# A change to a kernel

A Trainium2 kernel in raw Bass. Each change is traced through the code before it is run; then its result is given, and at the end why.

## The inputs

From the reference program:

~~~python
kernel_name = 'mk_flamingo_gated_d2_seqx_r4_f5c8e8'
~~~

The reference program's inputs, by name, type and shape:

~~~text
x: float32 [4, 512, 256]
ctx_1024: float32 [4, 512, 256]
mask_BxS2_bk1: bool [4, 512]
mask_SxS2_fk1: float32 [512, 512]
g_xattn: float32 [2]
g_ffn: float32 [2]
L0_xattn_relative_bias: float32 [1, 16, 512, 512]
L0_xattn_Wq: float32 [256, 256]
L0_xattn_bq: float32 [256]
L0_xattn_Wk: float32 [256, 256]
L0_xattn_bk: float32 [256]
L0_xattn_Wv: float32 [256, 256]
L0_xattn_bv: float32 [256]
L0_xattn_Wo: float32 [256, 256]
L0_xattn_bo: float32 [256]
L0_ffn_Wp1: float32 [256, 128]
L0_ffn_bp1: float32 [128]
L0_ffn_Wp2: float32 [128, 8]
L0_ffn_bp2: float32 [8]
L0_ffn_W1: float32 [8, 256, 512]
L0_ffn_b1: float32 [8, 512]
L0_ffn_W2: float32 [8, 512, 256]
L0_ffn_b2: float32 [8, 256]
L0_ffn_Wo: float32 [256, 256]
L0_ffn_bo: float32 [256]
L1_xattn_Wq: float32 [256, 256]
L1_xattn_bq: float32 [256]
L1_xattn_Wk: float32 [256, 256]
L1_xattn_bk: float32 [256]
L1_xattn_Wv: float32 [256, 256]
L1_xattn_bv: float32 [256]
L1_xattn_Wo: float32 [256, 256]
L1_xattn_bo: float32 [256]
L1_ffn_gate_w: float32 [8, 256]
L1_ffn_experts_gate_up: float32 [8, 704, 256]
L1_ffn_experts_down: float32 [8, 256, 352]
L1_ffn_shared_gate_w: float32 [704, 256]
L1_ffn_shared_up_w: float32 [704, 256]
L1_ffn_shared_down_w: float32 [256, 704]
L1_ffn_shared_expert_gate_w: float32 [1, 256]
~~~

## The kernel

This version passes the check below. Parts that the changes do not touch are left out, as marked.

~~~python
from contextlib import ExitStack
import concourse.bass as bass
from concourse import mybir
ALU = mybir.AluOpType
ACT = mybir.ActivationFunctionType
F32 = mybir.dt.float32
# ... lines 7 to 12 stand in the diff
N = B * S
DC = D // P
TT = N // P
QT = S // P
E0, F0, NAV = 8, 512, 128
E1, I1, SI = 8, 352, 704
# ... lines 19 to 22 left out
NEG = -1.0e30
MASK_C = -1000000000.0
# ... lines 25 to 30 stand in the diff
    stats_done, mv_done, var_ready = sem(tag + "stats_done"), sem(tag + "mv_done"), sem(tag + "var_ready")
    std_ready, rstd_ready = sem(tag + "std_ready"), sem(tag + "rstd_ready")
# ... lines 33 to 35 left out
    with nc.Block() as block:
        @block.vector
        def _(dve):
# ... lines 39 to 46 left out
            nc.vector.tensor_scalar(sb.rstd[:, :], sb.mv[:, :, 1], EPS, None, ALU.add).then_inc(var_ready, 1)
# ... lines 48 to 58 left out
        def _(act):
            act.wait_ge(var_ready, 1)
            nc.scalar.activation(sb.std[:, :], sb.rstd[:, :], ACT.Sqrt).then_inc(std_ready, 1)
            for g in range(G):
                act.wait_ge(turned, 2 * g + 2)
                nc.scalar.activation(sb.xT[:, 1, g * S:(g + 1) * S], sb.ps[:, (2 * g + 1) % 8, :],
                                     ACT.Copy).then_inc(copied_act, 1)
# ... lines 66 to 135 left out
        def _(pool):
            for n in range(NT):
                pool.wait_ge(mid_done, n + 1)
                nc.gpsimd.tensor_tensor(sb.parts[:, n % 2, 2, :], sb.rest[:, n % 2, :], sb.parts[:, n % 2, 1, :],
                                        ALU.subtract).then_inc(low_done, 1)
        @block.sync
        def _(sp):
            for n in range(NT):
                which, mo, b = place(n)
                sp.wait_ge(low_done, n + 1)
                sp.dma_start(dram.qk[which, :, mo * P:(mo + 1) * P, b * S:(b + 1) * S].rearrange("s p t -> p s t"),
                             sb.parts[:, n % 2, :, :]).then_inc(stored[n % 2], 16)
            for i in range(2):
                sp.wait_ge(stored[i], 16 * (NT // 2))
def attention_phase(nc, sem, sb, at, dram, bias_dram, tag):
    per_head_bias = bias_dram is not None
    K = KS + 1 if per_head_bias else KS
    LOADS = 2 * len(Q_PARTS) + (1 if per_head_bias else 0)
# ... lines 154 to 157 left out
    exp_done = sem(tag + "exp_done")
# ... lines 159 to 165 left out
    out_done = sem(tag + "out_done")
# ... lines 167 to 175 left out
    def before(hg, b):
        return (hg, b - 1) if b else (hg - 1, B - 1)
    def slot(b, j):
# ... lines 179 to 202 left out
            def body(hg, first, last):
                for b in range(1, B):
                    load_qk(hg, b)
                if not last:
                    load_qk(hg + 1, 0)
                    for j in range(HG if per_head_bias else 0):
                        sp.wait_ge(biased, hg * 64 + 4 * (M - HG + j) + 4 + 2)
                        load_bias(hg + 1, j)
# ... lines 211 to 367 left out
        def _(pool):
            pool.nop().then_inc(turned, 8)
            pool.nop().then_inc(av_done, 2)
            pool.nop().then_inc(out_turned, 1)
            def body(hg, first, last):
                for b in range(B):
                    pool.wait_ge(av_done, hg * B + b + 1)
                    src = sb.v[:, b * QT:(b + 1) * QT, :].rearrange("p t (g f) -> p g t f", g=GROUPS)
                    nc.gpsimd.tensor_copy(
                        at.vq[:, b % 2, :, :, 0:DH],
                        src[:, bass.ds(hg, 1), :, :].rearrange("p g t (j d) -> p (g t) j d", j=HG)).then_inc(v_ready, 1)
            groups(pool, body)
def output_phase(nc, sem, sb, w, tag):
    turned, copied, copied_act = sem(tag + "turned"), sem(tag + "copied"), sem(tag + "copied_act")
    bias_added, proj_done, added = sem(tag + "bias_added"), sem(tag + "proj_done"), sem(tag + "added")
    G = TT // 4
    with nc.Block() as block:
# ... lines 385 to 408 left out
        def _(act):
            for g in range(G):
                act.wait_ge(turned, 2 * g + 2)
                nc.scalar.activation(sb.xT[:, 1, g * S:(g + 1) * S], sb.ps[:, 2 * (g % 2) + 1, :],
                                     ACT.Copy).then_inc(copied_act, 1)
        @block.gpsimd
        def _(pool):
            for v in range(TT // 2):
                nc.gpsimd.tensor_tensor(sb.x[:, 2 * v:2 * v + 2, :], sb.x[:, 2 * v:2 * v + 2, :],
                                        w.bo[:, :].unsqueeze(1).to_broadcast([P, 2, D]),
                                        ALU.add).then_inc(bias_added, 1)
        @block.vector
        def _(dve):
# ... lines 422 to 424 left out
            for v in range(TT // 2):
                dve.wait_ge(bias_added, v + 1)
                dve.wait_ge(proj_done, v + 1)
                xs = sb.x[:, 2 * v:2 * v + 2, :].rearrange("p a d -> p (a d)")
                nc.vector.scalar_tensor_tensor(xs, sb.ps[:, 4 + v % 4, :], w.gate, xs,
                                               ALU.mult, ALU.add).then_inc(added, 1)
def routed_ffn_phase(nc, sem, sb, f, args, tag):
    r1_done, r1_kept, r2_done = sem(tag + "r1_done"), sem(tag + "r1_kept"), sem(tag + "r2_done")
    logits_kept, top_done, idx_done = sem(tag + "logits_kept"), sem(tag + "top_done"), sem(tag + "idx_done")
    loaded = [sem(tag + f"loaded{i}") for i in range(2)]
    up_done, gelu_done, down_done = sem(tag + "up_done"), sem(tag + "gelu_done"), sem(tag + "down_done")
    down_kept, out_done, added = sem(tag + "down_kept"), sem(tag + "out_done"), sem(tag + "added")
    hid_added = sem(tag + "hid_added")
    FC = F0 // P
    with nc.Block() as block:
# ... lines 440 to 493 left out
        def _(dve):
# ... lines 495 to 500 left out
            for b in range(B):
# ... lines 502 to 507 left out
                for v in range(2):
# ... lines 509 to 511 left out
                    xs = sb.x[:, t:t + 2, :].rearrange("p a d -> p (a d)")
# ... lines 513 to 515 left out
        def _(pool):
            for v in range(TT // 2):
                xs, hs = sb.x[:, 2 * v:2 * v + 2, :], f.gh[:, v % 2, :, :]
# ... lines 519 to 522 left out
                nc.gpsimd.tensor_scalar(hs, sb.tok[:, 2 * v:2 * v + 2, :], f.gate, None, ALU.mult).then_inc(f.scaled, 1)
                pool.wait_ge(f.scaled, v + 1)
                pool.wait_ge(hid_added, 2 * v + 1)
                nc.gpsimd.tensor_tensor(xs, xs, hs, ALU.add).then_inc(hid_added, 1)
        @block.sync
        def _(sp):
            sp.wait_ge(idx_done, 1)
            for b in range(B):
                e = sp.value_load(f.idx[b:b + 1, 0:1], min_val=0, max_val=E0 - 1)
                if b >= 2:
                    sp.wait_ge(down_done, DC * (b - 1))
                    sp.wait_ge(down_kept, DC * (b - 1))
                s = loaded[b % 2]
                sp.dma_start(f.w1[:, b % 2, :, :], args["L0_ffn_W1"][bass.ds(e, 1), :, :].rearrange(
                    "e (c p) f -> (e p) c f", p=P)).then_inc(s, 16)
                sp.dma_start(f.w2[:, b % 2, :, :], args["L0_ffn_W2"][bass.ds(e, 1), :, :].rearrange(
                    "e (c p) f -> (e p) c f", p=P)).then_inc(s, 16)
                sp.dma_start(f.b1[:, b % 2, :], args["L0_ffn_b1"][bass.ds(e, 1), :, :].rearrange(
# ... lines 541 to 706 stand in the diff
    ctx = ExitStack()
    with ctx:
        names = [0]
        layer_sems, used = [ctx.enter_context(ExitStack())], []
        def sem(name):
            used.append(layer_sems[0].enter_context(nc.semaphore(name)))
            return used[-1]
# ... lines 714 to 718 left out
        def dram(name, shape, dt):
            return nc.dram_tensor(name, shape, dt, kind="Internal").ap()
        sb, buf = Names(), buffers(ctx)
        sb.x = buf("x", [P, TT, D], F32)
        sb.tok = buf("tok", [P, TT, D], F32)
        sb.xT = buf("xT", [P, DC, N], F32)
        sb.ident = buf("ident", [P, P], F32)
        sb.stats = buf("stats", [P, TT, 6], F32)
        sb.mv = buf("mv", [P, TT, 2], F32)
        sb.std = buf("std", [P, TT], F32)
        sb.rstd = buf("rstd", [P, TT], F32)
# ... lines 730 to 740 stand in the diff
            with ExitStack() as mem:
                aw, buf = Names(), buffers(mem)
                aw.o = buf("o", [P, DC, D], F32)
                aw.bo = buf("bo", [P, D], F32)
                sb.v = buf("v", [P, TT, D], F32)
                with ExitStack() as pm:
# ... lines 747 to 758 left out
                    loads_phase(nc, sem, sb, aw, a, layer, x_loaded, scratch, t)
                    layernorm_phase(nc, sem, sb, x_loaded if layer == 0 else None, f"n{layer}_")
                    s2 = Names()
                    s2.qk = scratch.qk[layer]
                    projection_phase(nc, sem, sb, aw, s2, f"p{layer}_")
                with ExitStack() as am:
# ... lines 765 to 769 left out
                    p01 = buf("p", [P, 2, QT, S], F32)
                    t.p = [p01[:, i, :, :] for i in range(2)] + [
                        sb.xT[:, i, :].rearrange("p (t k) -> p t k", t=QT) for i in range(2)]
                    t.pT = buf("pT", [P, HG + 2, QT, S], F32)
                    t.vq = buf("vq", [P, 2, QT, HG, VW], F32)
                    t.oT = buf("oT", [P, S], F32)
                    t.nmax = buf("nmax", [P, 4, QT], F32)
# ... lines 777 to 782 stand in the diff
            with ExitStack() as fm:
                if layer == 0:
# ... lines 785 to 802 left out
                    f.gate, f.gate03, f.scaled = sb.gates[:, 2:3], sb.gate03[:, 0:1], sem("hid_scaled")
# ... lines 804 to 806 left out
                    with nc.Block() as block:
                        @block.sync
                        def _(sp):
                            for s in used:
                                sp.sem_clear(s)
                    layer_sems[0].close()
                    layer_sems[0] = ctx.enter_context(ExitStack())
# ... lines 814 to 833 stand in the diff
                        def _(sp):
# ... lines 835 to 847 stand in the diff
    mask_kept, mask_stored = sem(L + "mask_kept"), sem(L + "mask_stored")
    consts = sem(L + "consts")
    with nc.Block() as block:
        @block.sync
        def _(sp):
            n = 0
            if layer == 0:
                sp.dma_start(sb.rawg[:, 0:2], a["g_xattn"].partition_broadcast(P)).then_inc(loaded, 16)
                sp.dma_start(sb.rawg[:, 2:4], a["g_ffn"].partition_broadcast(P)).then_inc(loaded, 16)
                sp.dma_start(t.m8[:, :], a["keymask"]).then_inc(loaded, 16)
# ... lines 858 to 861 left out
            for dst, src in ((w.qk[:, 0, :, :], a[L + "Wq"]), (w.qk[:, 1, :, :], a[L + "Wk"]),
                             (w.v[:, :, :], a[L + "Wv"]), (w.o[:, :, :], a[L + "Wo"])):
                sp.dma_start(dst, src.rearrange("(c p) n -> p c n", p=P)).then_inc(loaded, 16)
            sp.dma_start(w.bqk[:, 0, :], a[L + "bq"]).then_inc(loaded, 16)
# ... lines 866 to 877 left out
        def _(dve):
            dve.wait_ge(ready, 1)
            nc.vector.tensor_scalar(w.bqk[:, 0, :], w.bqk[:, 0, :], SCALE, None, ALU.mult)
            if layer == 0:
                nc.vector.tensor_scalar(t.mf[:, :], t.m8[:, :].bitcast(U8), 1.0, -NEG, ALU.subtract, ALU.mult).then_inc(mask_kept, 1)
# ... lines 883 to 891 left out
        def _(act):
            if layer == 0:
                act.wait_ge(ready, 1)
                nc.scalar.activation(sb.gates[:, :], sb.rawg[:, :], ACT.Tanh).then_inc(ready2, 1)
        @block.gpsimd
        def _(pool):
            if layer == 0:
                nc.gpsimd.memset(sb.ident[:, :], 0.0).then_inc(consts, 1)
# ... lines 900 to 907 stand in the diff
        @block.gpsimd
        def _(pool):
            nc.gpsimd.memset(at.vq[:, :, :, :, :], 0.0).then_inc(cleared, 1)
            pool.wait_ge(cleared, 1)
            nc.gpsimd.memset(at.vq[:, :, :, :, DH:DH + 1], 1.0).then_inc(cleared, 1)
            if layer == 0:
                pool.wait_ge(cleared, 2)
                nc.gpsimd.memset(at.qs[KS:KS + 1, :, :, :], 1.0)
        if layer == 1:
            @block.sync
            def _(sp):
                sp.dma_start(at.bias[:, 0, :, :], a["mask"].rearrange("(t p) k -> p t k", p=P)).then_inc(loaded, 16)
            @block.vector
            def _(dve):
                dve.wait_ge(loaded, 16)
                nc.vector.tensor_scalar(at.bias[:, 0, :, :], at.bias[:, 0, :, :], MASK_C, None, ALU.mult)
def routed_loads(nc, sem, sb, f, a):
    loaded, ready = sem("rl_loaded"), sem("rl_ready")
# ... lines 926 to 937 left out
        def _(dve):
            dve.wait_ge(ready, 1)
            nc.vector.tensor_scalar(f.bo[:, :], f.bo[:, :], sb.gate03[:, 0:1], None, ALU.mult)
def kernel(**inputs):
# ... lines 942 to 946 left out
    gate, up = i["L1_ffn_shared_gate_w"], i["L1_ffn_shared_up_w"]
    down = i["L1_ffn_shared_down_w"]
    gate_up = _np.concatenate([i["L1_ffn_experts_gate_up"]] + [
# ... lines 950 to 973 left out
    arrays, args = {}, {}
    for name, v in laid.items():
        v = _np.ascontiguousarray(v)
        arrays[f"in_{name}"] = v
        args[name] = nc.dram_tensor(f"in_{name}", v.shape, _mybir.dt.from_np(v.dtype), kind="ExternalInput").ap()
# ... lines 979 to 982 left out
~~~

## The check

Each version is built for the chip and then run in the instruction-level simulator with its race detector on. The run must end, and the outputs must be finite and agree with the reference within bounds. A version can fail by a data race, a semaphore race, a deadlock, NaN or inf, wrong values, a read of memory that it has not written, or a refusal by the build. The simulator fills memory that was never written with NaN and refuses most reads of bytes that still belong to an earlier tile.

## Change 1, to the kernel above

~~~diff
--- before.py
+++ after.py
@@ -7,6 +7,7 @@
 BF16 = mybir.dt.bfloat16
 U32 = mybir.dt.uint32
 U8 = mybir.dt.uint8
+I32 = mybir.dt.int32
 P = 128
 B, S, D = 4, 512, 256
 H, DH = 16, 16
@@ -25,6 +26,7 @@
 Q_PARTS = [0, 1, 2, 0, 1, 0]
 K_PARTS = [0, 0, 0, 1, 1, 2]
 KS = DH * len(Q_PARTS)
+SLOT_TILES = -(-(2 * TT + E1 - 1) // 4) * 4
 def chunks(n):
     return [(a, min(P, n - a)) for a in range(0, n, P)]
 def layernorm_phase(nc, sem, sb, x_loaded, tag):
@@ -541,166 +543,386 @@
                     "e p c -> (e p) c")).then_inc(s, 16)
                 sp.dma_start(f.b2[:, b % 2, :], args["L0_ffn_b2"][bass.ds(e, 1), :, :].rearrange(
                     "e p c -> (e p) c")).then_inc(s, 16)
-def gating_phase(nc, sem, sb, m, tag):
-    logits_done, top_done, idx_done, idxf_done = (sem(tag + n) for n in ("logits_done", "top_done", "idx_done", "idxf_done"))
-    exp_done, chain, shared_done = sem(tag + "exp_done"), sem(tag + "chain"), sem(tag + "shared_done")
-    E = E1
+def mixture_phase(nc, sem, sb, m, args, scr, zeroed, out):
+    E, IC, ST = E1, chunks(I1), SLOT_TILES
+    UP = B * len(IC)
+    logits_done, logits_kept, exp_done = sem("logits_done"), sem("logits_kept"), sem("scores_exp")
+    shared_gate, hot_ready, ranks_done = sem("shared_gate"), sem("hot_ready"), sem("ranks_done")
+    slots_ready, scattered = sem("slots_ready"), sem("scattered")
+    chain = sem("route_chain")
+    half_loaded = [sem(f"half_loaded{i}") for i in range(2)]
+    experts_loaded = sem("experts_loaded")
+    s_up, s_silu, s_prod = sem("shared_up"), sem("shared_silu"), sem("shared_prod")
+    s_down, x_added = sem("shared_down"), sem("x_added")
+    padded = sem("padded")
+    xg_loaded = [sem(f"xg_loaded{i}") for i in range(4)]
+    x_turned = sem("x_turned")
+    xT_kept = sem("xT_kept")
+    up_done = sem("up_done")
+    silu_done = sem("silu_done")
+    prod_done = sem("prod_done")
+    h_turned = sem("h_turned")
+    hT_kept = sem("hT_kept")
+    down_done = sem("down_done")
+    y_kept = sem("y_kept")
+    y_stored = [sem(f"y_stored{i}") for i in range(4)]
+    y_gathered = [sem(f"y_gathered{i}") for i in range(4)]
+    y_added = sem("y_added")
+    out_done = sem("out_done")
+    def shared_tile(half, b, i):
+        return half * UP + b * len(IC) + i
+    def tiles(eng, body):
+        body(0, True, False)
+        with eng.Fori(1, ST // 4 - 1) as it:
+            body(it, False, False)
+        body(ST // 4 - 1, False, True)
     with nc.Block() as block:
+        @block.sync
+        def _(sp):
+            for half in range(2):
+                sp.dma_start(m.sgu[:, half, :, :], args["gate_up"][E + half].rearrange("(c p) f -> p c f", p=P)
+                             ).then_inc(half_loaded[half], 16)
+                for i, (a, n) in enumerate(IC):
+                    sp.dma_start(m.sdn[0:n, half, i, :], args["down"][E + half, a:a + n, :]
+                                 ).then_inc(half_loaded[half], 16)
+            for e in range(E):
+                sp.dma_start(m.gu[:, e, :, :], args["gate_up"][e].rearrange("(c p) f -> p c f", p=P)
+                             ).then_inc(experts_loaded, 16)
+            for i, (a, n) in enumerate(IC):
+                sp.dma_start(m.dn[0:n, :, i, :], args["down"][0:E, a:a + n, :].rearrange("e p f -> p e f")
+                             ).then_inc(experts_loaded, 16)
+            sp.wait_ge(scattered, 16 * 2 * TT)
+            def body(it, first, last):
+                for u in range(4):
+                    sp.wait_ge(x_turned, it * 4 + (u + 1))
+                    sp.dma_start(m.xg[:, u, :], scr.xs.rearrange("(i u p) d -> i u p d", u=4, p=P)[
+                        bass.ds(it, 1), u, :, :].rearrange("i p d -> (i p) d")).then_inc(xg_loaded[u], 16)
+            tiles(sp, body)
+            for b in range(B):
+                sp.wait_ge(y_added, 2 * QT * (b + 1))
+                sp.dma_start(out[b].rearrange("(t p) d -> p t d", p=P), sb.x[:, b * QT:(b + 1) * QT, :]
+                             ).then_inc(out_done, 16)
+            sp.wait_ge(out_done, 16 * B)
+        @block.gpsimd
+        def _(pool):
+            nc.gpsimd.memset(m.tri[:, 0, :], 1.0).then_inc(padded, 1)
+            pool.wait_ge(padded, 1)
+            nc.gpsimd.memset(m.tri[:, 1, :], 1.0).then_inc(padded, 1)
+            pool.wait_ge(padded, 2)
+            nc.gpsimd.affine_select(out=m.tri[:, 0, :], in_=m.tri[:, 0, :], compare_op=ALU.is_gt, fill=0.0,
+                                    base=0, pattern=[[1, P]], channel_multiplier=-1).then_inc(padded, 1)
+            pool.wait_ge(padded, 3)
+            nc.gpsimd.iota(m.count_i[:, :], pattern=[[1, ST]], base=0, channel_multiplier=0).then_inc(padded, 1)
+            pool.wait_ge(padded, 4)
+            nc.gpsimd.tensor_copy(m.count[:, :], m.count_i[:, :]).then_inc(padded, 1)
+            pool.wait_ge(padded, 5)
+            nc.gpsimd.memset(m.hs[:, :, I1:len(IC) * P], 0.0).then_inc(padded, 1)
+            pool.nop().then_inc(x_turned, 4)
+            for u in range(4):
+                pool.nop().then_inc(y_stored[u], 16)
+            pool.wait_ge(zeroed, 16)
+            pool.wait_ge(slots_ready, 1)
+            for t in range(TT):
+                for c in range(2):
+                    pool.indirect_dma_start(
+                        out=scr.xs, out_offset=bass.IndirectOffsetOnAxis(ap=m.slot[:, c, t:t + 1], axis=0),
+                        in_=sb.tok[:, t, :], in_offset=None).then_inc(scattered, 16)
+            def body(it, first, last):
+                for u in range(4):
+                    pool.wait_ge(y_kept, it * 4 + (u + 1 + 2))
+                    pool.dma_start(scr.ys.rearrange("(i u p) d -> i u p d", u=4, p=P)[
+                        bass.ds(it, 1), u, :, :].rearrange("i p d -> (i p) d"), m.y[:, u, :]).then_inc(y_stored[u], 16)
+            tiles(pool, body)
+            for u in range(4):
+                pool.wait_ge(y_stored[u], 16 * (ST // 4 + 1))
+            for t in range(TT):
+                for c in range(2):
+                    n = 2 * t + c
+                    if n >= 4:
+                        pool.wait_ge(y_added, n - 3)
+                    pool.indirect_dma_start(
+                        out=m.yg[:, n % 4, :], out_offset=None, in_=scr.ys,
+                        in_offset=bass.IndirectOffsetOnAxis(ap=m.slot[:, c, t:t + 1], axis=0)
+                    ).then_inc(y_gathered[n % 4], 16)
         @block.tensor
         def _(pe):
+            pe.nop().then_inc(up_done, 2)
+            pe.nop().then_inc(h_turned, 2)
+            pe.nop().then_inc(down_done, 2)
+            def shared_up(half, b):
+                for i, (a, n) in enumerate(IC):
+                    k = shared_tile(half, b, i)
+                    if k >= 2:
+                        pe.wait_ge(s_prod, k - 1)
+                    for g in range(2):
+                        for c in range(DC):
+                            last = nc.tensor.matmul(sb.ps[0:n, 2 * (k % 2) + g, :],
+                                                    m.sgu[:, half, c, g * I1 + a:g * I1 + a + n],
+                                                    sb.xT[:, c, b * S:(b + 1) * S], start=(c == 0), stop=(c == DC - 1))
+                    last.then_inc(s_up, 1)
+            def shared_down(half, b):
+                pe.wait_ge(s_prod, half * UP + (b + 1) * len(IC))
+                for q in range(QT):
+                    d = half * TT + b * QT + q
+                    if d >= 2:
+                        pe.wait_ge(x_added, d - 1)
+                    for i, (a, n) in enumerate(IC):
+                        last = nc.tensor.matmul(sb.ps[:, 4 + q % 2, 0:D], m.h[0:n, b % 2, i, q * P:(q + 1) * P],
+                                                m.sdn[0:n, half, i, :], start=(i == 0), stop=(i == len(IC) - 1))
+                    last.then_inc(s_down, 1)
             for t in range(TT):
                 for c in range(DC):
-                    last = nc.tensor.matmul(sb.ps[:, 0, t * 16:t * 16 + E + 1], sb.xT[:, c, t * P:(t + 1) * P],
+                    last = nc.tensor.matmul(sb.ps[:, 7, t * 16:t * 16 + E + 1], sb.xT[:, c, t * P:(t + 1) * P],
                                             m.gw[:, c, :], start=(c == 0), stop=(c == DC - 1))
             last.then_inc(logits_done, 1)
+            pe.wait_ge(half_loaded[0], 16 * (1 + len(IC)))
+            shared_up(0, 0)
+            shared_up(0, 1)
+            shared_down(0, 0)
+            pe.wait_ge(hot_ready, 1)
+            pe.wait_ge(padded, 3)
+            hot = m.hot[:, 2, :, :].rearrange("p t e -> p (t e)")
+            nc.tensor.matmul(sb.ps[:, 6, 0:TT * E], m.tri[:, 0, :], hot, start=True, stop=True)
+            nc.tensor.matmul(sb.ps[:, 7, 0:TT * E], m.tri[:, 1, :], hot, start=True, stop=True).then_inc(ranks_done, 1)
+            for b in range(2, B):
+                shared_up(0, b)
+                shared_down(0, b - 1)
+            shared_down(0, B - 1)
+            def turn_x(it, u):
+                pe.wait_ge(xg_loaded[u % 4], (it + (u // 4 + 1)) * 16)
+                pe.wait_ge(xT_kept, it * 4 + (u + 1))
+                for c in range(DC):
+                    last = nc.tensor.transpose(sb.ps[:, 4, c * P:(c + 1) * P], m.xg[:, u % 4, c * P:(c + 1) * P],
+                                               sb.ident[:, :])
+                last.then_inc(x_turned, 1)
+            def up(it, u, e):
+                pe.wait_ge(xT_kept, it * 4 + (u + 2))
+                pe.wait_ge(prod_done, it * 4 + (u + 1))
+                for g in range(2):
+                    for c in range(DC):
+                        last = nc.tensor.matmul(
+                            sb.ps[:, 2 * (u % 2) + g, 0:I1], m.xgT[:, u % 2, c, :],
+                            m.gu[:, bass.ds(e, 1), c, g * I1:(g + 1) * I1].rearrange("p e f -> p (e f)"),
+                            start=(c == 0), stop=(c == DC - 1))
+                last.then_inc(up_done, 1)
+            def turn_h(it, u):
+                pe.wait_ge(prod_done, it * 4 + (u + 3))
+                pe.wait_ge(hT_kept, it * 4 + (u + 1))
+                for i in range(len(IC)):
+                    last = nc.tensor.transpose(sb.ps[:, 5, i * P:(i + 1) * P], m.hs[:, u % 2, i * P:(i + 1) * P],
+                                               sb.ident[:, :])
+                last.then_inc(h_turned, 1)
+            def down(it, u, e):
+                pe.wait_ge(hT_kept, it * 4 + (u + 2))
+                pe.wait_ge(y_kept, it * 4 + (u + 1))
+                for i, (a, n) in enumerate(IC):
+                    last = nc.tensor.matmul(sb.ps[:, 6 + u % 2, 0:D], m.hT[0:n, u % 2, i, :],
+                                            m.dn[0:n, bass.ds(e, 1), i, :].rearrange("p e f -> p (e f)"),
+                                            start=(i == 0), stop=(i == len(IC) - 1))
+                last.then_inc(down_done, 1)
+            def expert_of(it, u):
+                col = m.tile_expert[0:1, :].rearrange("p (i u) -> p i u", u=4)[:, bass.ds(it, 1), u]
+                return pe.value_load(col, min_val=0, max_val=E - 1)
+            pe.wait_ge(experts_loaded, 16 * (E + len(IC)))
+            pe.wait_ge(slots_ready, 1)
+            pe.wait_ge(s_prod, UP)
+            pe.wait_ge(x_added, TT)
+            turn_x(0, 0)
+            def body(it, first, last):
+                for u in range(4):
+                    if not (first and u == 0):
+                        turn_h(it, u - 1)
+                    up(it, u, expert_of(it, u))
+                    if not (last and u == 3):
+                        turn_x(it, u + 1)
+                    if not (first and u == 0):
+                        before = (it, u - 1) if u else (it - 1, 3)
+                        down(it, u - 1, expert_of(*before))
+                if last:
+                    turn_h(it, 3)
+                    down(it, 3, expert_of(it, 3))
+            tiles(pe, body)
+            pe.wait_ge(prod_done, ST + 2)
+            pe.wait_ge(hT_kept, ST + 1)
+            pe.wait_ge(half_loaded[1], 16 * (1 + len(IC)))
+            shared_up(1, 0)
+            for b in range(1, B):
+                shared_up(1, b)
+                shared_down(1, b - 1)
+            shared_down(1, B - 1)
+        @block.scalar
+        def _(act):
+            act.nop().then_inc(xT_kept, 1)
+            act.nop().then_inc(hT_kept, 1)
+            act.wait_ge(chain, 1)
+            nc.scalar.activation(m.e[:, :, :], m.e[:, :, :], ACT.Exp).then_inc(exp_done, 1)
+            nc.scalar.activation(m.sw[:, :], m.lg[:, :, E], ACT.Sigmoid).then_inc(shared_gate, 1)
+            def shared_silu(half):
+                for b in range(B):
+                    for i, (a, n) in enumerate(IC):
+                        k = shared_tile(half, b, i)
+                        act.wait_ge(s_up, k + 1)
+                        if k >= 2:
+                            act.wait_ge(s_prod, k - 1)
+                        nc.scalar.activation(m.g[0:n, k % 2, :], sb.ps[0:n, 2 * (k % 2), :],
+                                             ACT.Silu).then_inc(s_silu, 1)
+            def keep_x(it, u):
+                act.wait_ge(x_turned, it * 4 + (u + 1 + 4))
+                act.wait_ge(up_done, it * 4 + (u + 1))
+                nc.scalar.activation(m.xgT[:, u % 2, :, :].rearrange("p c s -> p (c s)"), sb.ps[:, 4, 0:D],
+                                     ACT.Copy).then_inc(xT_kept, 1)
+            def silu(it, u):
+                act.wait_ge(up_done, it * 4 + (u + 1 + 2))
+                nc.scalar.activation(m.gs[:, u % 2, :], sb.ps[:, 2 * (u % 2), 0:I1], ACT.Silu).then_inc(silu_done, 1)
+            def keep_h(it, u):
+                act.wait_ge(h_turned, it * 4 + (u + 1 + 2))
+                act.wait_ge(down_done, it * 4 + (u + 1))
+                nc.scalar.activation(m.hT[:, u % 2, :, :].rearrange("p i s -> p (i s)"),
+                                     sb.ps[:, 5, 0:len(IC) * P], ACT.Copy).then_inc(hT_kept, 1)
+            shared_silu(0)
+            keep_x(0, 0)
+            def body(it, first, last):
+                for u in range(4):
+                    if not (first and u == 0):
+                        keep_h(it, u - 1)
+                    silu(it, u)
+                    if not (last and u == 3):
+                        keep_x(it, u + 1)
+                if last:
+                    keep_h(it, 3)
+            tiles(act, body)
+            shared_silu(1)
         @block.vector
         def _(dve):
-            steps = [0]
+            dve.nop().then_inc(prod_done, 2)
+            dve.nop().then_inc(y_kept, 2)
+            steps, adds = [0], [0]
             def link(ins):
                 steps[0] += 1
                 ins.then_inc(chain, 1)
                 dve.wait_ge(chain, steps[0])
-            lg = sb.ps[:, 0, 0:TT * 16].rearrange("p (t w) -> p t w", w=16)
-            dve.wait_ge(logits_done, 1)
-            for t in range(TT):
-                last = nc.vector.max(m.top[:, t, :], lg[:, t, 0:E])
-            last.then_inc(top_done, 1)
-            dve.wait_ge(top_done, 1)
-            link(nc.vector.tensor_tensor(m.e[:, :, :], lg[:, :, 0:E], m.top[:, :, 0:1].to_broadcast([P, TT, E]),
-                                         ALU.subtract))
-            dve.wait_ge(exp_done, 1)
-            link(nc.vector.tensor_reduce(m.sum[:, :], m.e[:, :, :], mybir.AxisListType.X, ALU.add))
-            link(nc.vector.reciprocal(m.rsum[:, :], m.sum[:, :]))
-            link(nc.vector.tensor_tensor(m.e[:, :, :], m.e[:, :, :], m.rsum[:, :].unsqueeze(2).to_broadcast([P, TT, E]),
-                                         ALU.mult))
-            for t in range(TT):
-                last = nc.vector.max(m.top[:, t, :], m.e[:, t, :])
-            link(last)
-            for t in range(TT):
-                last = nc.vector.max_index(m.idx[:, t, :], m.top[:, t, :], m.e[:, t, :])
-            link(last)
-            link(nc.vector.tensor_copy(m.idxf[:, :, :], m.idx[:, :, :]))
-            iota = m.iota[:, :].unsqueeze(1).to_broadcast([P, TT, E])
-            link(nc.vector.tensor_tensor(m.hot[:, 0, :, :], iota, m.idxf[:, :, 0:1].to_broadcast([P, TT, E]), ALU.is_equal))
-            link(nc.vector.tensor_tensor(m.hot[:, 1, :, :], iota, m.idxf[:, :, 1:2].to_broadcast([P, TT, E]), ALU.is_equal))
-            link(nc.vector.tensor_tensor(m.hot[:, 0, :, :], m.hot[:, 0, :, :], m.hot[:, 1, :, :], ALU.add))
-            link(nc.vector.tensor_tensor(m.e[:, :, :], m.e[:, :, :], m.hot[:, 0, :, :], ALU.mult))
-            link(nc.vector.tensor_scalar(m.w[:, :, 0:E], m.e[:, :, :], m.gate, None, ALU.mult))
-            dve.wait_ge(shared_done, 1)
-            link(nc.vector.tensor_scalar(m.w[:, :, E], m.sw[:, :], m.gate, None, ALU.mult))
-        @block.scalar
-        def _(act):
-            lg = sb.ps[:, 0, 0:TT * 16].rearrange("p (t w) -> p t w", w=16)
-            act.wait_ge(chain, 1)
-            nc.scalar.activation(m.e[:, :, :], m.e[:, :, :], ACT.Exp).then_inc(exp_done, 1)
-            nc.scalar.activation(m.sw[:, :], lg[:, :, E], ACT.Sigmoid).then_inc(shared_done, 1)
-        @block.gpsimd
-        def _(pool):
-            pool.nop().then_inc(idxf_done, 1)
-            pool.nop().then_inc(idx_done, 1)
-def expert_phase(nc, sem, sb, m, args, out, tag):
-    loaded = [sem(tag + f"loaded{i}") for i in range(2)]
-    up_done, silu_done, prod_done = sem(tag + "up_done"), sem(tag + "silu_done"), sem(tag + "prod_done")
-    down_done, added = sem(tag + "down_done"), sem(tag + "added")
-    out_done = sem(tag + "out_done")
-    IC = chunks(I1)
-    NE = E1 + SI // I1
-    UN = len(IC) * B
-    with nc.Block() as block:
-        @block.sync
-        def _(sp):
-            def load(e, par):
-                s = loaded[par]
-                sp.dma_start(m.gu[:, par, :, :], args["gate_up"][bass.ds(e, 1), :, :].rearrange(
-                    "e (c p) f -> (e p) c f", p=P)).then_inc(s, 16)
-                d = args["down"][bass.ds(e, 1), :, :]
+            def by_expert(col):
+                return col.to_broadcast([P, TT, E])
+            def gating():
+                lg = sb.ps[:, 7, 0:TT * 16].rearrange("p (t w) -> p t w", w=16)
+                dve.wait_ge(logits_done, 1)
+                nc.vector.tensor_copy(m.lg[:, :, :], lg[:, :, 0:E + 1]).then_inc(logits_kept, 1)
+                dve.wait_ge(logits_kept, 1)
+                for t in range(TT):
+                    last = nc.vector.max(m.top[:, t, :], m.lg[:, t, 0:E])
+                last.then_inc(logits_kept, 1)
+                dve.wait_ge(logits_kept, 2)
+                link(nc.vector.tensor_tensor(m.e[:, :, :], m.lg[:, :, 0:E], by_expert(m.top[:, :, 0:1]), ALU.subtract))
+                dve.wait_ge(exp_done, 1)
+                link(nc.vector.tensor_reduce(m.sum[:, :], m.e[:, :, :], mybir.AxisListType.X, ALU.add))
+                link(nc.vector.reciprocal(m.rsum[:, :], m.sum[:, :]))
+                link(nc.vector.tensor_tensor(m.e[:, :, :], m.e[:, :, :], by_expert(m.rsum[:, :].unsqueeze(2)), ALU.mult))
+                for t in range(TT):
+                    last = nc.vector.max(m.top[:, t, :], m.e[:, t, :])
+                link(last)
+                for t in range(TT):
+                    last = nc.vector.max_index(m.idx[:, t, :], m.top[:, t, :], m.e[:, t, :])
+                link(last)
+                link(nc.vector.tensor_copy(m.idxf[:, :, :], m.idx[:, :, :]))
+                iota = m.count[:, 0:E].unsqueeze(1).to_broadcast([P, TT, E])
+                dve.wait_ge(padded, 5)
+                for c in range(2):
+                    link(nc.vector.tensor_tensor(m.hot[:, c, :, :], iota, by_expert(m.idxf[:, :, c:c + 1]), ALU.is_equal))
+                nc.vector.tensor_tensor(m.hot[:, 2, :, :], m.hot[:, 0, :, :], m.hot[:, 1, :, :], ALU.add).then_inc(hot_ready, 1)
+                for c in range(2):
+                    link(nc.vector.tensor_tensor(m.sel[:, :, :], m.hot[:, c, :, :], m.e[:, :, :], ALU.mult))
+                    link(nc.vector.tensor_reduce(m.w[:, c, :], m.sel[:, :, :], mybir.AxisListType.X, ALU.add))
+                dve.wait_ge(shared_gate, 1)
+                link(nc.vector.tensor_copy(m.w[:, 2, :], m.sw[:, :]))
+                link(nc.vector.tensor_scalar(m.w[:, :, :], m.w[:, :, :], m.gate, None, ALU.mult))
+            def slots():
+                dve.wait_ge(ranks_done, 1)
+                tile = [P, TT, E]
+                before = sb.ps[:, 6, 0:TT * E].rearrange("p (t e) -> p t e", e=E)
+                link(nc.vector.tensor_copy(m.total[:, :, :], sb.ps[:, 7, 0:TT * E].rearrange("p (t e) -> p t e", e=E)))
+                for e in range(E):
+                    last = nc.vector.tensor_tensor_scan(m.upto[:, :, e], m.tri[:, 1, 0:TT], m.total[:, :, e], 0.0,
+                                                        ALU.mult, ALU.add)
+                link(last)
+                link(nc.vector.tensor_scalar(m.edge[:, :], m.count[:, 0:TT], float(P), None, ALU.mult))
+                link(nc.vector.tensor_tensor(m.above[:, :, :], m.upto[:, TT - 1, :].unsqueeze(2).to_broadcast([P, E, TT]),
+                                             m.edge[:, :].unsqueeze(1).to_broadcast([P, E, TT]), ALU.is_gt))
+                link(nc.vector.tensor_reduce(m.tiles[:, :], m.above[:, :, :], mybir.AxisListType.X, ALU.add))
+                link(nc.vector.tensor_tensor_scan(m.ends[:, :], m.tri[:, 1, 0:E], m.tiles[:, :], 0.0, ALU.mult, ALU.add))
+                link(nc.vector.tensor_tensor(m.starts[:, :], m.ends[:, :], m.tiles[:, :], ALU.subtract))
+                link(nc.vector.tensor_scalar(m.starts[:, :], m.starts[:, :], float(P), None, ALU.mult))
+                link(nc.vector.tensor_tensor(m.upto[:, :, :], m.upto[:, :, :], m.total[:, :, :], ALU.subtract))
+                link(nc.vector.tensor_tensor(m.upto[:, :, :], m.upto[:, :, :], before, ALU.add))
+                link(nc.vector.tensor_tensor(m.upto[:, :, :], m.upto[:, :, :],
+                                             m.starts[:, :].unsqueeze(1).to_broadcast(tile), ALU.add))
+                for c in range(2):
+                    link(nc.vector.tensor_tensor(m.sel[:, :, :], m.hot[:, c, :, :], m.upto[:, :, :], ALU.mult))
+                    link(nc.vector.tensor_reduce(m.slotf[:, c, :], m.sel[:, :, :], mybir.AxisListType.X, ALU.add))
+                link(nc.vector.tensor_copy(m.slot[:, :, :], m.slotf[:, :, :]))
+                link(nc.vector.tensor_tensor(m.past[:, :, :], m.count[:, :].unsqueeze(2).to_broadcast([P, ST, E]),
+                                             m.ends[:, :].unsqueeze(1).to_broadcast([P, ST, E]), ALU.is_ge))
+                link(nc.vector.tensor_reduce(m.tile_f[:, :], m.past[:, :, :], mybir.AxisListType.X, ALU.add))
+                link(nc.vector.tensor_scalar(m.tile_f[:, :], m.tile_f[:, :], float(E - 1), None, ALU.min))
+                nc.vector.tensor_copy(m.tile_expert[:, :], m.tile_f[:, :]).then_inc(slots_ready, 1)
+            def shared_prod(half, b):
                 for i, (a, n) in enumerate(IC):
-                    sp.dma_start(m.dn[0:n, par, i, :], d[:, a:a + n, :].rearrange("e p f -> (e p) f")).then_inc(s, 16)
-            load(0, 0)
-            load(1, 1)
-            with sp.Fori(0, NE // 2 - 1) as ee:
-                for par in range(2):
-                    sp.wait_ge(down_done, ee * (2 * TT) + (par + 1) * TT + 2 * QT)
-                    load(ee * 2 + (par + 2), par)
-            for g in range(4):
-                sp.wait_ge(added, NE * TT - TT + 4 * (g + 1) + 4)
-                sp.dma_start(out.rearrange("b (t p) d -> p (b t) d", p=P)[:, 4 * g:4 * g + 4, :],
-                             sb.x[:, 4 * g:4 * g + 4, :]).then_inc(out_done, 16)
-            sp.wait_ge(out_done, 64)
-        LOADS = 1 + len(IC)
-        def experts(eng, body):
-            with eng.Fori(0, NE // 2) as ee:
-                for par in range(2):
-                    body(ee, par)
-        @block.tensor
-        def _(pe):
-            pe.nop().then_inc(down_done, 2 * QT)
-            def up(ee, par, b, i):
-                a, n = IC[i]
-                k = par * UN + b * len(IC) + i
-                pe.wait_ge(prod_done, ee * (2 * UN) + k + 1)
-                for half in range(2):
-                    for c in range(DC):
-                        last = nc.tensor.matmul(sb.ps[0:n, 2 * (k % 2) + half, :],
-                                                m.gu[:, par, c, half * I1 + a:half * I1 + a + n],
-                                                sb.xT[:, c, b * S:(b + 1) * S], start=(c == 0), stop=(c == DC - 1))
-                last.then_inc(up_done, 1)
-            def down(ee, par, b):
-                pe.wait_ge(prod_done, ee * (2 * UN) + par * UN + (b + 1) * len(IC) + 2)
+                    k, g = shared_tile(half, b, i), half * B + b
+                    dve.wait_ge(s_silu, k + 1)
+                    if i == 0 and g >= 2:
+                        dve.wait_ge(s_down, QT * (g - 1))
+                    nc.vector.tensor_tensor(m.h[0:n, b % 2, i, :], m.g[0:n, k % 2, :],
+                                            sb.ps[0:n, 2 * (k % 2) + 1, :], ALU.mult).then_inc(s_prod, 1)
+            def shared_add(half, b):
                 for q in range(QT):
-                    k = par * TT + b * QT + q
-                    pe.wait_ge(added, ee * (2 * TT) + k + 1)
-                    for i, (a, n) in enumerate(IC):
-                        last = nc.tensor.matmul(sb.ps[:, 4 + q, 0:D], m.h[0:n, b % 2, i, q * P:(q + 1) * P],
-                                                m.dn[0:n, par, i, :], start=(i == 0), stop=(i == len(IC) - 1))
-                    last.then_inc(down_done, 1)
-            def body(ee, par):
-                pe.wait_ge(loaded[par], (ee + 1) * (16 * LOADS))
-                for b in range(B):
-                    for i in range(len(IC)):
-                        up(ee, par, b, i)
-                    if b >= 1:
-                        down(ee, par, b - 1)
-                down(ee, par, B - 1)
-            experts(pe, body)
-        @block.scalar
-        def _(act):
-            act.nop().then_inc(silu_done, 2)
-            def body(ee, par):
-                for b in range(B):
-                    for i, (a, n) in enumerate(IC):
-                        k = par * UN + b * len(IC) + i
-                        act.wait_ge(up_done, ee * (2 * UN) + k + 1)
-                        act.wait_ge(prod_done, ee * (2 * UN) + k + 1)
-                        nc.scalar.activation(m.g[0:n, k % 2, :], sb.ps[0:n, 2 * (k % 2), :],
-                                             ACT.Silu).then_inc(silu_done, 1)
-            experts(act, body)
-        @block.vector
-        def _(dve):
-            dve.nop().then_inc(prod_done, 2)
-            dve.nop().then_inc(added, 4)
-            def add(ee, par, b):
-                for q in range(QT):
-                    k = par * TT + b * QT + q
                     t = b * QT + q
-                    dve.wait_ge(down_done, ee * (2 * TT) + k + 1 + 2 * QT)
-                    wcol = m.w[:, t, :].rearrange("p (u v) -> p u v", v=2)[:, bass.ds(ee, 1), par:par + 1]
-                    nc.vector.scalar_tensor_tensor(sb.x[:, t, :], sb.ps[:, 4 + q, 0:D],
-                                                   wcol.rearrange("p u v -> p (u v)"), sb.x[:, t, :],
-                                                   ALU.mult, ALU.add).then_inc(added, 1)
-            def body(ee, par):
-                for b in range(B):
-                    for i, (a, n) in enumerate(IC):
-                        k = par * UN + b * len(IC) + i
-                        dve.wait_ge(silu_done, ee * (2 * UN) + k + 1 + 2)
-                        if i == 0:
-                            dve.wait_ge(down_done, ee * (2 * TT) + par * TT + (b + 1) * QT)
-                        nc.vector.tensor_tensor(m.h[0:n, b % 2, i, :], m.g[0:n, k % 2, :],
-                                                sb.ps[0:n, 2 * (k % 2) + 1, :], ALU.mult).then_inc(prod_done, 1)
-                    if b >= 1:
-                        add(ee, par, b - 1)
-                add(ee, par, B - 1)
-            experts(dve, body)
+                    dve.wait_ge(s_down, half * TT + t + 1)
+                    nc.vector.scalar_tensor_tensor(sb.x[:, t, :], sb.ps[:, 4 + q % 2, 0:D], m.w[:, 2, t:t + 1],
+                                                   sb.x[:, t, :], ALU.mult, ALU.add).then_inc(x_added, 1)
+            def expert_add(b):
+                dve.wait_ge(x_added, TT + (b + 1) * QT)
+                for t in range(b * QT, (b + 1) * QT):
+                    for c in range(2):
+                        n = 2 * t + c
+                        if c == 1:
+                            dve.wait_ge(y_added, n)
+                        dve.wait_ge(y_gathered[n % 4], 16 * (n // 4 + 1))
+                        nc.vector.scalar_tensor_tensor(sb.x[:, t, :], m.yg[:, n % 4, :], m.w[:, c, t:t + 1],
+                                                       sb.x[:, t, :], ALU.mult, ALU.add).then_inc(y_added, 1)
+            gating()
+            shared_prod(0, 0)
+            shared_prod(0, 1)
+            shared_add(0, 0)
+            slots()
+            for b in range(2, B):
+                shared_prod(0, b)
+                shared_add(0, b - 1)
+            shared_add(0, B - 1)
+            def prod(it, u):
+                dve.wait_ge(silu_done, it * 4 + (u + 1))
+                dve.wait_ge(h_turned, it * 4 + (u + 1))
+                nc.vector.tensor_tensor(m.hs[:, u % 2, 0:I1], m.gs[:, u % 2, :], sb.ps[:, 2 * (u % 2) + 1, 0:I1],
+                                        ALU.mult).then_inc(prod_done, 1)
+            def keep_y(it, u):
+                dve.wait_ge(down_done, it * 4 + (u + 1 + 2))
+                dve.wait_ge(y_stored[u], (it + 1) * 16)
+                nc.vector.tensor_copy(m.y[:, u, :], sb.ps[:, 6 + u % 2, 0:D]).then_inc(y_kept, 1)
+            def body(it, first, last):
+                for u in range(4):
+                    prod(it, u)
+                    if u:
+                        keep_y(it, u - 1)
+                    elif not first:
+                        keep_y(it - 1, 3)
+                if last:
+                    keep_y(it, 3)
+            tiles(dve, body)
+            shared_prod(1, 0)
+            for b in range(1, B):
+                shared_prod(1, b)
+                shared_add(1, b - 1)
+                expert_add(b - 1)
+            shared_add(1, B - 1)
+            expert_add(B - 1)
 class Names:
     pass
 def build(nc, a, out):
@@ -730,11 +952,13 @@
         sb.gates = buf("gates", [P, 4], F32)
         sb.rawg = buf("rawg", [P, 4], F32)
         sb.gate03 = buf("gate03", [P, 1], F32)
-        sb.iota = buf("iota", [P, E1], F32)
+        sb.zeros = buf("zeros", [P, D], F32)
         sb.ps = ctx.enter_context(nc.psum_tensor("ps", [P, 8, 512], F32))
         x_loaded = [sem(f"x_loaded{i}") for i in range(4)]
         scratch = Names()
         scratch.keymask = dram("keymask_scratch", [B, S], BF16)
+        scratch.xs = dram("slots_in", [SLOT_TILES * P, D], F32)
+        scratch.ys = dram("slots_out", [SLOT_TILES * P, D], F32)
         scratch.qk = [dram(f"qk_scratch{i}", [2, 3, D, N], BF16) for i in range(2)]
         for layer in range(2):
             L = f"L{layer}_"
@@ -777,6 +1001,16 @@
                     t.rsum = buf("rsum", [P, QT, HG], F32)
                     s2.keymask = scratch.keymask
                     attention_setup(nc, sem, sb, t, a, layer, f"s{layer}_")
+                    if layer == 1:
+                        zeroed, cleared0 = sem("zeroed"), sem("zeros_ready")
+                        with nc.Block() as block:
+                            @block.gpsimd
+                            def _(pool):
+                                nc.gpsimd.memset(sb.zeros[:, :], 0.0).then_inc(cleared0, 1)
+                                pool.wait_ge(cleared0, 1)
+                                pool.dma_start(scratch.xs.rearrange("(r p) d -> p r d", p=P),
+                                               sb.zeros[:, :].unsqueeze(1).to_broadcast([P, SLOT_TILES, D])
+                                               ).then_inc(zeroed, 16)
                     attention_phase(nc, sem, sb, t, s2, a["bias"] if layer == 0 else None, f"a{layer}_")
                 aw.gate = sb.gates[:, layer:layer + 1]
                 output_phase(nc, sem, sb, aw, f"o{layer}_")
@@ -814,20 +1048,46 @@
                 else:
                     m, buf = Names(), buffers(fm)
                     m.gw = buf("gw", [P, DC, E1 + 1], F32)
+                    m.lg = buf("lg", [P, TT, E1 + 1], F32)
                     m.top = buf("top", [P, TT, 8], F32)
                     m.e = buf("e", [P, TT, E1], F32)
                     m.sum = buf("sum", [P, TT], F32)
                     m.rsum = buf("rsum", [P, TT], F32)
                     m.idx = buf("idx", [P, TT, 8], U32)
                     m.idxf = buf("idxf", [P, TT, 8], F32)
-                    m.hot = buf("hot", [P, 2, TT, E1], F32)
-                    m.w = buf("w", [P, TT, E1 + 2], F32)
+                    m.hot = buf("hot", [P, 3, TT, E1], F32)
+                    m.sel = buf("sel", [P, TT, E1], F32)
+                    m.w = buf("w", [P, 3, TT], F32)
                     m.sw = buf("sw", [P, TT], F32)
-                    m.gu = buf("gu", [P, 2, DC, 2 * I1], F32)
-                    m.dn = buf("dn", [P, 2, 3, D], F32)
+                    m.tri = buf("tri", [P, 2, P], F32)
+                    m.count_i = buf("count_i", [P, SLOT_TILES], I32)
+                    m.count = buf("count", [P, SLOT_TILES], F32)
+                    m.total = buf("total", [P, TT, E1], F32)
+                    m.upto = buf("upto", [P, TT, E1], F32)
+                    m.edge = buf("edge", [P, TT], F32)
+                    m.above = buf("above", [P, E1, TT], F32)
+                    m.tiles = buf("tiles", [P, E1], F32)
+                    m.ends = buf("ends", [P, E1], F32)
+                    m.starts = buf("starts", [P, E1], F32)
+                    m.slotf = buf("slotf", [P, 2, TT], F32)
+                    m.slot = buf("slot", [P, 2, TT], U32)
+                    m.past = buf("past", [P, SLOT_TILES, E1], F32)
+                    m.tile_f = buf("tile_f", [P, SLOT_TILES], F32)
+                    m.tile_expert = buf("tile_expert", [P, SLOT_TILES], I32)
+                    m.sgu = buf("sgu", [P, 2, DC, 2 * I1], F32)
+                    m.sdn = buf("sdn", [P, 2, 3, D], F32)
+                    m.gu = buf("gu", [P, E1, DC, 2 * I1], F32)
+                    m.dn = buf("dn", [P, E1, 3, D], F32)
                     m.g = buf("g", [P, 2, S], F32)
                     m.h = buf("h", [P, 2, 3, S], F32)
-                    m.gate, m.iota = sb.gates[:, 3:4], sb.iota
+                    m.xg = buf("xg", [P, 4, D], F32)
+                    m.xgT = buf("xgT", [P, 2, DC, P], F32)
+                    m.gs = buf("gs", [P, 2, I1], F32)
+                    m.hs = buf("hs", [P, 2, 3 * P], F32)
+                    m.hT = buf("hT", [P, 2, 3, P], F32)
+                    m.y = buf("y", [P, 4, D], F32)
+                    m.yg = buf("yg", [P, 4, D], F32)
+                    m.gate = sb.gates[:, 3:4]
                     gw_loaded = sem("gw_loaded")
                     with nc.Block() as block:
                         @block.sync
@@ -835,13 +1095,7 @@
                             sp.dma_start(m.gw[:, :, :], a["gate_w"].rearrange("(c p) e -> p c e", p=P)).then_inc(gw_loaded, 16)
                             sp.wait_ge(gw_loaded, 16)
                     layernorm_phase(nc, sem, sb, None, "n3_")
-                    gating_phase(nc, sem, sb, m, "g_")
-                    wcopy = sem("wcopy")
-                    with nc.Block() as block:
-                        @block.vector
-                        def _(dve):
-                            nc.vector.tensor_copy(m.w[:, :, E1 + 1], m.w[:, :, E1]).then_inc(wcopy, 1)
-                    expert_phase(nc, sem, sb, m, a, out, "e_")
+                    mixture_phase(nc, sem, sb, m, a, scratch, zeroed, out)
 def loads_phase(nc, sem, sb, w, a, layer, x_loaded, scratch, t):
     L = f"L{layer}_xattn_"
     loaded, ready, ready2 = sem(L + "loaded"), sem(L + "ready"), sem(L + "ready2")
@@ -900,8 +1154,6 @@
                 pool.wait_ge(consts, 1)
                 nc.gpsimd.affine_select(out=sb.ident[:, :], in_=sb.ident[:, :], compare_op=ALU.not_equal, fill=1.0,
                                         base=0, pattern=[[-1, P]], channel_multiplier=1).then_inc(consts, 1)
-                for e in range(E1):
-                    nc.gpsimd.memset(sb.iota[:, e:e + 1], float(e))
 def attention_setup(nc, sem, sb, at, a, layer, tag):
     loaded, cleared, onesrow = sem(tag + "loaded"), sem(tag + "cleared"), sem(tag + "onesrow")
     with nc.Block() as block:
~~~

### Trace

1. The hunks, in order.
- `I32`; `SLOT_TILES` = 4·ceil((2·16+8−1)/4) = 40.
- `gating_phase` and `expert_phase` become one block, `mixture_phase`. It uses PSUM banks 0-7, about forty semaphores, and DRAM `xs` and `ys` of 5120 rows.
- `sb.iota` gives way to `sb.zeros`; `xs` and `ys` are declared.
- A layer-1 block zeroes `xs` and increments `zeroed`.
- New `m.*` buffers appear and all eight experts' weights become resident.
- The `wcopy` block goes, and the iota memsets go.

2. Space. Weights: `sgu` 11264 + `sdn` 6144 + `gu` 45056 + `dn` 24576 = 87040 bytes. `g`, `h`, `xg`, `xgT`, `gs`, `hs`, `hT`, `y`, `yg` add 39680. The small buffers are near 11 KiB, and the resident `x`, `tok`, `xT` with the rest near 52 KiB. The sum is about 187 KiB against about 208 KiB usable. It fits by a wide margin.

3. Are `iota`, `zeroed` and `xs` sound? The iota values now come from `m.count[:, 0:E]`, and the vector engine waits `padded` 5, which the copy into `m.count` reaches. `zeroed` is made in layer 1, after the layer-0 clear. The zero DMA waits `cleared0` first, and pool waits `zeroed` 16 before any scatter. `sb.zeros` has no later writer. Closed.

4. Routing arithmetic. `affine_select` keeps 1 where j − p > 0, so `tri[p, j]` = 1 for p < j; as the transposed operand it yields exclusive ranks in bank 6. The all-ones half yields tile totals in bank 7. An expert gets at most 2048 tokens, so `above` needs edges 0..1920, 16 values: `count[:, 0:TT]`. The sum of the ceilings is at most 39 tiles, below 40. Slots stay below 5120 and are distinct. `tile_expert` is clipped at 7, so tile 39 reads a valid expert and zeroed rows. Finite and in bounds.

5. Bank 7 holds the logits first. `m.lg` is copied out before `hot_ready`, and the PE waits `hot_ready` before overwriting it. Bank 6 is last read as `before` in `slots()`; the first expert `down` follows the PE's `slots_ready` wait. Each vector instruction there has at most one PSUM input. Closed.

6. Shared half 0 by hand. `shared_up` k=2 waits `s_prod` 1, k=5 waits 4. `shared_down(0,0)` waits `s_prod` 3, and d=2 waits `x_added` 1. The vector engine adds after `shared_prod(0, 1)`, whose ups are already issued, so no cycle. `shared_prod(0, 2)`: g=2 waits `s_down` 4, produced by `shared_down(0, 0)`. g=3 waits 8, from `shared_down(0, 1)`, issued after `shared_up(0, 2)`. Half 1: g=4 waits 12, g=6 waits 20 = 16 + 4 from `shared_down(1, 0)`. All are reachable.

7. Expert loop counts. `tiles` runs 0, then `Fori(1, 9)` = 1..8, then 9. Trip 0, u=0: `turn_x` needs `xg_loaded[0]` 16 and `xT_kept` 1 (the nop). `up` needs `xT_kept` 2 and `prod_done` 1 (nop of 2). `silu` needs `up_done` 3. `prod` needs `silu_done` 1 and `h_turned` 1 (nop of 2). Middle trip it=4, u=0, tile 16: `turn_h(4, -1)` waits `prod_done` 18 = 2 + 16 products, tile 15; `down` then uses expert (3,3), tile 15. `turn_x(it, 4)` waits `xg_loaded[0]` at (it+2)·16, the load of the next trip. Last: the PE's `prod_done` 42 = ST+2 and `hT_kept` 41 = ST+1 are both reached.

8. Double buffers. `up` of tile n waits for the product of n−2, protecting banks 0-3. It thereby protects `gs`, because `silu` n waits `up` n. `keep_x` n waits for the up of n−2, protecting `xgT`. `prod` n waits for the turn of n−2, protecting `hs`. `down` n waits for the kept y of n−2, protecting banks 6 and 7. `keep_y` on slot u waits `y_stored[u]` (it+1)·16, the nop plus it earlier stores. Single banks 4 and 5 are guarded by `xT_kept` and `hT_kept`. Before shared half 1 reuses banks 0-5, the waits of step 7 cover 0-3 and 5, and the last `up` has waited for bank 4's last copy. No collision.

9. Could a pre-increment be met by the wrong increment? `x_turned` gets 4 from one pool nop. SP's first wait, for 1, can only be met by that nop, since the PE's first increment depends on SP's load. `y_stored` follows the same shape: pool's first store needs `y_kept` 3, two from the nop and one real. Closed.

10. Gather and output. Pool waits `y_stored[u]` 176 = 16·11, one nop and ten stores. Gather n waits `y_added` n−3, so the reader of slot n%4 is done and one increment is in flight per `y_gathered`. The c=1 add waits `y_added` n, ordering the read-modify-write of `sb.x[:, t, :]`. `expert_add` waits `x_added` 20, 24, 28, 32. SP stores after `y_added` 8(b+1). Scatters share `scattered`, and only the full 512 is awaited.

11. `hs` padding: `nc.gpsimd.memset(m.hs[:, :, I1:len(IC) * P], 0.0).then_inc(padded, 1)` takes `padded` to 6. The PE's third transpose reads columns 256..383, pad included. Does anything wait for 6? No printed wait does: the PE waits 3, the vector engine 5. What remains is pool's own sequence: the memset, then nops, then the scatters that SP awaits before any `xg` load, and every `turn_h` follows those loads. The Trainium skill's PSUM page says a nop's increment is no completion signal, so `x_turned` does not close it. The scatters are software-DGE instructions built on the same Q7 cores, and the skill's overview of TensorE calls GPSIMD per-Q7 strict FIFO. Yet the GPSIMD page warns that core k starts its next instruction while other cores may still write. So the order rests on pool's queue followed by a long DMA chain. In time the memset ends far earlier, and rows 96..127 of the third transposed block are never used, as `m.hT[0:n]` has n=96. Values are safe; a strict happens-before detector might object.

12. Operand legality. GPSIMD touches SBUF only. The fp32 transposes go to fp32 PSUM. `value_load` reads an int32 [1,1] element on partition 0 after `slots_ready`. Index tiles are [128,1] uint32. The matmuls are 352, 512 and 256 wide, within a bank. `max` and `max_index` work over 8 values. No refusal shows.

13. Weighing. Counts, banks and routing all close. The riskiest new access is the transpose reading `hs` padding. It is closed by pool's order ahead of the scatters together with SP's `scattered` wait of 512, rather than by a direct wait. A data race there is the chief residual risk. The forecast is a pass.

Verdict before the run: it passes the check (chance of passing: 66 in 100).

### Result

The version failed with a data race.

~~~text
RaceCondition: Single-core race (core 0)
READ(hs_112) without proper synchronization with prior op WRITE(hs_112) which is Pool instruction #125, but this READ is only synchronized with Pool instructions through #124.
Prior Instruction I-11356 :  PL Memset wait:S[padded]>=5 out=[dt.float32@hs_112_set+352:[[768, 128], [384, 2], [1, 32]]] mode=Const constant=0  update:S[padded]++1
Current Instruction I-11866 :  PE Matmult out=[dt.float32@ps_set+2816:[[4096, 128], [1, 128]]] in=[dt.float32@ident_4_set:[[128, 128], [1, 128]], dt.float32@hs_112_set+256:[[768, 128], [1, 128]]] start_tensor_calc=True stop_tensor_calc=True is_transpose=True tile_size=(128, 128) tile_position=(0, 0)  update:S[h_turned]++1
~~~

## Trying a fix

Step 11 already names this fault: Pool #125, the `hs` memset at offset 352, takes `padded` to 6, while the PE is synchronized only through #124. The third transpose reads from offset 256. The PE has to wait for `padded` 6 before any `turn_h`.

~~~diff
--- before.py
+++ after.py
@@ -725,4 +725,5 @@
                 return pe.value_load(col, min_val=0, max_val=E - 1)
             pe.wait_ge(experts_loaded, 16 * (E + len(IC)))
+            pe.wait_ge(padded, 6)
             pe.wait_ge(slots_ready, 1)
             pe.wait_ge(s_prod, UP)
~~~

Pool makes exactly six increments of `padded`, chained by its own waits, and none depends on the PE, so the new wait is reachable and counts the memset itself. It stands before every `turn_h`, and the loop needs no further wait for the padding. No space or count changes. The remaining risk lies past the stopped read, in the middle trips, the indirect gathers and shared half 1; their counts close by hand. Chance of passing: 85 in 100.

The patched version stopped with an error in the simulator.

~~~text
RuntimeError: Attempt to update semaphore #158 y_stored0 in software dma but it must start at 0 and instead its value is 16
~~~

### A second try, on top of the first

The padding race of the first try is gone, and a second fault that it hid now shows. Pool runs `pool.nop().then_inc(y_stored[u], 16)` for each slot before anything else, and its first store in trip 0 then increments the same semaphore by software DMA. Such a semaphore must be 0 at its first DMA use, but `y_stored0` is 16. Step 9 accepts this pre-increment by looking only at the order of the waits. All four slots have the same slip. The nops exist to satisfy `(it + 1) * 16` in `keep_y`. Before trip `it` a slot has had exactly `it` stores, so without the nops the wait is `it * 16`, and ten stores end at 160, not 176. The other printed DMA semaphores of the mixture phase get no nop.

~~~diff
--- before.py
+++ after.py
@@ -619,6 +619,4 @@
             nc.gpsimd.memset(m.hs[:, :, I1:len(IC) * P], 0.0).then_inc(padded, 1)
             pool.nop().then_inc(x_turned, 4)
-            for u in range(4):
-                pool.nop().then_inc(y_stored[u], 16)
             pool.wait_ge(zeroed, 16)
             pool.wait_ge(slots_ready, 1)
@@ -635,5 +633,5 @@
             tiles(pool, body)
             for u in range(4):
-                pool.wait_ge(y_stored[u], 16 * (ST // 4 + 1))
+                pool.wait_ge(y_stored[u], 16 * (ST // 4))
             for t in range(TT):
                 for c in range(2):
@@ -906,5 +904,5 @@
             def keep_y(it, u):
                 dve.wait_ge(down_done, it * 4 + (u + 1 + 2))
-                dve.wait_ge(y_stored[u], (it + 1) * 16)
+                dve.wait_ge(y_stored[u], it * 16)
                 nc.vector.tensor_copy(m.y[:, u, :], sb.ps[:, 6 + u % 2, 0:D]).then_inc(y_kept, 1)
             def body(it, first, last):
~~~

Each `y_stored` now starts at 0 and only its stores raise it. The wait in trip 0 is for 0 and passes; trip 9 waits 144, the nine earlier stores, and pool's final wait is 160. A slot is still overwritten only after its last store, and a store still follows `y_kept`, so no cycle arises. The remaining risk is in code not yet run: later software DMAs, the gathers and the second shared half. Chance of passing: 82 in 100.

The patched version passed the check.

The run confirms the edits together: the PE's wait for 6 supplies the missing order, and `y_stored` starts at 0 with its waits lowered to match. The patched version was not run on a chip. No buffer reuse loses its guard, and no part of the change is given up. Try 2's "before anything else" is false: Pool's `padded` sequence and the `x_turned` nop come first. The printed lines show no third place to mend.

## Why change 1 failed

For the race, the rule is that a Pool instruction's end, with no drain, barrier or later Pool compute instruction behind it, is proved by a wait that its own increment must meet. By the Trainium skill's GPSIMD page, completion gates whoever waits on the semaphore, not the next Pool instruction, so the nops and scatters behind the memset prove nothing about it. Each earlier increment of `padded` is waited on before the next, so a wait for 6 proves this memset. Before the change there was no `m.hs` and no padding: the old expert phase kept its products in `m.h` and read only the `n` rows that it had written.

For the second fault, the rule is in the Trainium skill's DMA page, and the message ties it to software DMA: a semaphore that software DMAs increment must be 0 at its first DMA use. A pre-increment by nop suits `x_turned`, which no DMA raises, and not `y_stored`.

On a chip the code makes the missing wait for `padded` 6 harmless (not run). `hs` columns 352 to 383 become rows 96 to 127 of the third block, and `down` reads `m.hT[0:n, ...]` with n = 96 there. The product writes only columns below 352.

The trace in hindsight. Step 11 went wrong. It found the exact place and answered its own question: "No printed wait does: the PE waits 3, the vector engine 5." It then let "pool's own sequence" stand for order and closed with "Values are safe; a strict happens-before detector might object". The check names a data race as a failure whatever the values, so unused rows could not close it.

The step had even cited the two facts that decide the case: a nop's increment is no completion signal, and a core may start the next Pool instruction while others still write. The per-Q7 FIFO it leaned on orders each core with itself only, and all eight cores write this memset. Step 13 repeated the error: "closed by pool's order ahead of the scatters together with SP's `scattered` wait of 512". That wait proves the scatters ended.

Step 9 went wrong too. "`y_stored` follows the same shape" holds for the order of the waits, but `x_turned` is raised by compute instructions and `y_stored` by software DMA. Steps 8 and 10 counted the nop into their waits: the arithmetic was right, and the patched version drops 16 from each.

The other counts in steps 6 to 10 and step 2's exact byte sums recount correctly. Step 2's rough figures, near 11 KiB and near 52 KiB, each run one to two KiB above the printed buffers (about 9.8 and 50.2 KiB), which leaves the fit unchanged. Step 12's list of matmul widths omits the 9- and 128-wide ones.

To carry over. When a change adds a Pool instruction whose output another engine reads, with no drain, barrier or later Pool compute instruction behind it, find a wait that the instruction's own increment must meet before that read. A later nop or DMA on the Pool queue, with no wait for the instruction's increment and no drain of Pool in between, does not prove its end, and bytes that are read but later discarded still count as a race to the checker. Where a nop pre-increments a semaphore, check also what else raises it: one that a software DMA increments must be 0 at its first DMA use, so here the waits were lowered instead.
